# A change to a kernel

A Trainium2 kernel in raw Bass. Each change is traced through the code before it is run; then its result is given, and at the end why.

## The inputs

The reference program's inputs, by name, type and shape:

~~~text
x: float32 [1250, 512]
src: int32 [20000]
dst: int32 [20000]
node_vec1: float32 [1250, 1]
L0_gnn_W1: float32 [128, 512]
L0_gnn_b1: float32 [128]
L0_gnn_W2: float32 [64, 128]
L0_gnn_b2: float32 [64]
L0_gnn_Wd1: float32 [128, 64]
L0_gnn_bd1: float32 [128]
L0_gnn_Wd2: float32 [256, 128]
L0_gnn_bd2: float32 [256]
L0_gnn_Wd3: float32 [512, 256]
L0_gnn_bd3: float32 [512]
L1_gnn_f_w1: float32 [64, 16]
L1_gnn_f_b1: float32 [16]
L1_gnn_f_w2: float32 [16, 16]
L1_gnn_f_b2: float32 [16]
L1_gnn_s1_w: float32 [4, 16, 512]
L1_gnn_s1_b: float32 [4, 512]
L1_gnn_b1_w: float32 [4, 16, 512]
L1_gnn_b1_b: float32 [4, 512]
L1_gnn_wq: float32 [4, 512, 512]
L1_gnn_bq: float32 [4, 512]
L1_gnn_wk: float32 [4, 512, 512]
L1_gnn_bk: float32 [4, 512]
L1_gnn_wv: float32 [4, 512, 512]
L1_gnn_bv: float32 [4, 512]
L1_gnn_wo: float32 [4, 512, 512]
L1_gnn_bo: float32 [4, 512]
L1_gnn_s2_w: float32 [4, 16, 512]
L1_gnn_s2_b: float32 [4, 512]
L1_gnn_b2_w: float32 [4, 16, 512]
L1_gnn_b2_b: float32 [4, 512]
L1_gnn_m_w1: float32 [4, 512, 512]
L1_gnn_m_b1: float32 [4, 512]
L1_gnn_m_w2: float32 [4, 512, 512]
L1_gnn_m_b2: float32 [4, 512]
~~~

## The kernel

This version passes the check below. Parts that the changes do not touch are left out, as marked.

~~~python
from contextlib import ExitStack
import numpy as np
import concourse.bass as bass
from concourse import mybir
F32 = mybir.dt.float32
F32R = mybir.dt.float32r
BF16 = mybir.dt.bfloat16
F16 = mybir.dt.float16
I32 = mybir.dt.int32
ALU = mybir.AluOpType
ACT = mybir.ActivationFunctionType
N = 1250
NT = 10
R = N // NT
E = 20000
D = 512
KT = D // 128
EPS = 1e-5
BLOCKS, HEADS = 4, 4
# ... lines 20 to 32 left out
NOISE = 16
# ... lines 34 to 41 left out
def identity(pool, zeroed, done, t):
    pool.memset(t, 0.0).then_inc(zeroed, 1)
    pool.wait_ge(zeroed, 1)
    pool.affine_select(out=t, in_=t, compare_op=ALU.not_equal, fill=1.0, base=0,
                       pattern=[[-1, 128]], channel_multiplier=1).then_inc(done, 1)
def count_edges(nc, src, dst, counts, onehot_a, scratch):
    ctx = ExitStack()
    with ctx:
        def sb(name, shape, dt):
            return ctx.enter_context(nc.sbuf_tensor(name, shape, dt))
        def sem(name):
            return ctx.enter_context(nc.semaphore(name))
# ... lines 54 to 65 left out
        edges_in, ids_in, counts_zero = sem("edges_in"), sem("ids_in"), sem("counts_zero")
        prep, group_copied, onehots_ready = sem("prep"), sem("group_copied"), sem("onehots_ready")
        ps_filled, ps_drained = sem("ps_filled"), sem("ps_drained")
        parts_ready, parts_added = sem("parts_ready"), sem("parts_added")
        H1 = 313
        split = [(0, H1), (H1, HALF - H1)]
        with nc.Block() as block:
            @block.sync
            def _(sp):
# ... lines 75 to 77 left out
            def _(pool):
# ... lines 79 to 85 left out
            def _(v):
# ... lines 87 to 98 left out
                def onehots(half, first, pair):
                    for k, of in enumerate((ends[:, 0, :], ends[:, 1, :], weight[:, :])):
                        v.tensor_copy(now[:, k, half * GT:(half + 1) * GT],
                                      of[:, bass.ds(first, GT)]).then_inc(group_copied, 1)
# ... lines 103 to 130 left out
            def _(pe):
# ... lines 132 to 144 left out
            def _(act):
                with act.Fori(0, GROUPS // 2) as p:
                    for half in range(2):
                        for m in range(NT):
# ... lines 149 to 152 left out
                            act.activation(packed[:, k % 2, H1:HALF], ps[0:R, k % 4, 1, 0:HALF - H1],
                                           ACT.Copy).then_inc(ps_drained, 1)
def row_stats(v, x, i, stats, mean_var, done, count):
    v.bn_stats(stats[:, i, :], x[:, i, :]).then_inc(done, 1)
    v.wait_ge(done, count + 1)
    v.bn_aggr(mean_var[:, i, :], stats[:, i, :]).then_inc(done, 1)
def gcn_layer(nc, x_in, w1, b1, w2, b2, wd1, bd1, wd2, bd2, wd3, bd3, x_keep, x, counts, logc, ident):
# ... lines 160 to 162 left out
    with ctx:
        def sb(name, shape, dt=F32):
            return ctx.enter_context(nc.sbuf_tensor(name, shape, dt))
        def sem(name):
            return ctx.enter_context(nc.semaphore(name))
# ... lines 168 to 183 left out
        eps_col = sb("eps_col", [R, 1])
# ... lines 185 to 189 left out
        x_loaded, w_loaded, b_loaded = sem("x_loaded"), sem("w_loaded"), sem("b_loaded")
        ones_in, zeroed, ident_in = sem("ones_in"), sem("ident_zeroed"), sem("ident_in")
        stats_done, sqrt_done, rstd_done, h_ready = sem("stats_done"), sem("sqrt_done"), sem("rstd_done"), sem("h_ready")
        d_filled, d_drained = sem("d_filled"), sem("d_drained")
        a_filled, a_drained = sem("a_filled"), sem("a_drained")
        deg_ready, deg_sqrt, dinv_ready = sem("deg_ready"), sem("deg_sqrt"), sem("dinv_ready")
        t_sum, t_ready = sem("t_sum"), sem("t_ready")
        x_biased, x1_ready, x1_stored = sem("x_biased"), sem("x1_ready"), sem("x1_stored")
        log_in, log_done, log_masked = sem("log_in"), sem("log_done"), sem("log_masked")
# ... lines 199 to 205 left out
        for at, name in enumerate(["hw1", "agg1", "hw2", "agg2", "y3"]):
            d_jobs[name] = NT + 1 + at * NT
        with nc.Block() as block:
            @block.sync
            def _(sp):
# ... lines 211 to 225 left out
            def _(pool):
                pool.memset(ones[:, :], 1.0).then_inc(ones_in, 1)
                pool.memset(eps_col[:, :], EPS).then_inc(ones_in, 1)
                identity(pool, zeroed, ident_in, ident)
                pool.wait_ge(b_loaded, 80)
                for i in range(NT):
                    pool.wait_ge(h_ready, i + 1)
                    pool.tensor_tensor(xb[:, i, :], xb[:, i, :], bd3b[:, :], ALU.add).then_inc(x_biased, 1)
            @block.vector
            def _(v):
# ... lines 236 to 282 left out
                for i in range(NT):
                    k = d_jobs["y3"] + i
                    v.wait_ge(d_filled, k + 1)
                    v.wait_ge(x_biased, i + 1)
# ... lines 287 to 298 left out
            def _(act):
# ... lines 300 to 305 left out
                def root(variance_count):
                    act.wait_ge(stats_done, variance_count)
                    act.activation(rstd[:, :], mean_var[:, :, 1], ACT.Sqrt, bias=eps_col[:, 0:1]).then_inc(sqrt_done, 1)
                def drain(k, out, rows, cols, func=ACT.Copy, bias=0.0):
                    act.wait_ge(a_filled, k + 1)
                    act.activation(out, psa[0:rows, k % 4, 0:cols], func, bias=bias).then_inc(a_drained, 1)
# ... lines 312 to 315 left out
                for c in range(MC):
                    drain(4 + c, wd3T[:, c, :], 128, D)
# ... lines 318 to 347 left out
            def _(pe):
# ... lines 349 to 387 left out
                def rows(job, srcT, w, width, tiles):
# ... lines 389 to 410 left out
                rows("hw1", lambda c: hT[:, c, :], lambda c: w1T[:, c, :], HID, KT)
# ... lines 412 to 415 left out
                rows("hw2", lambda c: rT[:, :], lambda c: w2T[:, :], LAT, 1)
# ... lines 417 to 420 left out
                for c, (at, n) in enumerate(CHUNKS):
# ... lines 422 to 426 left out
                for m in range(MC):
                    for c, (at, n) in enumerate(CHUNKS):
# ... lines 429 to 431 left out
                                  start=True, stop=True).then_inc(a_filled, 1)
                pe.wait_ge(a_drained, a_end)
# ... lines 434 to 439 stand in the diff
        nonlocal at
        s = "TU"[at % 2]
# ... lines 442 to 446 left out
    for g in range(PAIRS):
# ... lines 448 to 452 left out
TU_USES, V_SLOT, PART_SLOT, OUT_SLOT = turns()
# ... lines 454 to 456 left out
MLP_USES = {"A": 2, "B": 2, "T": 0, "U": 0}
BLOCK_USES = {s: HEADS_USES[s] + MLP_USES[s] for s in "ABTU"}
# ... lines 459 to 467 stand in the diff
    return b * BLOCK_USES[s] + (HEADS_USES[s] + u)
def score_slot(i):
    return ("B", 1 + i // 2) if i % 2 == 0 else ("A", 2 + i // 2)
def transformer(nc, noise, p, x_keep, out, x, logc, ident):
    ctx = ExitStack()
    with ctx:
        def sb(name, shape, dt=F32):
            return ctx.enter_context(nc.sbuf_tensor("c_" + name, shape, dt))
        def halves(name, shape):
            return sb(name + "h", shape, F32R), sb(name + "l", shape, F32R)
        def sem(name):
            return ctx.enter_context(nc.semaphore("c_" + name))
        def overlay(*tensors):
            with ExitStack() as scope:
                return [scope.enter_context(nc.sbuf_tensor("c_" + n, s, d)) for n, s, d in tensors]
        yTh, yTl = halves("yT", [128, KT, N])
# ... lines 484 to 486 left out
        stage = sb("stage", [128, D])
        mod_w = sb("mod_w", [128, 2, D], F32R)
        condh = sb("cond_parts", [128, N], F32R)
        bq, bk, bv = sb("bq", [DH, 1]), sb("bk", [DH, 1]), sb("bv", [DH, 1])
        row_bias, mb1 = sb("row_bias", [R, D]), sb("mb1", [128, KT])
        stats, mean_var = sb("stats", [R, NT, 6]), sb("mean_var", [R, NT, 2])
        rstd, shift, eps_col = sb("rstd", [R, NT]), sb("shift", [R, NT]), sb("eps_col", [R, 1])
        row_max, neg_max = sb("row_max", [R, NT]), sb("neg_max", [R, NT])
# ... lines 495 to 500 stand in the diff
        xn, yT_tile = (xn1, xn2), (yT1, yT2)
        angle, turn, turn_i, hidden, cond = overlay(
            ("angle", [2 * NFREQ, N], F32), ("turn", [2 * NFREQ, N], F32), ("turn_i", [2 * NFREQ, N], I32),
            ("hidden", [NOISE, N], F32), ("cond", [32, N], F32))
        probsTh, probsTl = halves("probsT", [R, NT, 2 * R])
        probs = sb("probs", [R, 2, N])
        qh, ql = halves("q", [DH, N])
        kh, kl = halves("k", [DH, N])
        vh, vl = halves("v", [R, NT, DH])
# ... lines 510 to 515 stand in the diff
                "U": ctx.enter_context(nc.psum_tensor("slot_U", [128, 512], F32))}
        filled = {s: sem(f"slot_{s}_filled") for s in "ABTU"}
        drained = {s: sem(f"slot_{s}_drained") for s in "ABTU"}
        staged, mod_staged, hi_split, lo_split = sem("staged"), sem("mod_staged"), sem("weight_hi"), sem("weight_lo")
        head_b_in, mlp_b_in, row_bias_in = sem("head_biases_in"), sem("mlp_bias_in"), sem("row_bias_in")
        product_filled, product_drained = sem("product_filled"), sem("product_drained")
        scale_filled, y_ready = sem("scale_filled"), sem("y_ready")
        stats_done, var_ready, root_done = sem("stats_done"), sem("var_ready"), sem("root_done")
        inv_root, shift_ready, xn_ready = sem("inv_root"), sem("shift_ready"), sem("xn_ready")
        x_biased, scaled = sem("x_biased"), sem("scaled")
        yT_filled, yT_taken, yT_lo, q_hi, k_hi, v_hi, probsT_hi, oT_hi, up_hi = (
            sem(n) for n in ("yT_filled", "yT_taken", "yT_lo", "q_hi", "k_hi", "v_hi", "probsT_hi", "oT_hi", "up_hi"))
        k_part, k_lo, up_relu = sem("k_part_filled"), sem("k_lo"), sem("up_relu")
        max_ready, probs_ready, inv_ready = sem("max_ready"), sem("probs_ready"), sem("inv_ready")
        x1_in, sum_ready, stored = sem("x1_in"), sem("sum_ready"), sem("stored")
        waits_passed = {nc.vector: sem("dve_waits_passed"), nc.sync: sem("sp_waits_passed")}
        product_banks = (slot["A"][0:R, 0:D], slot["A"][0:R, 512:512 + D])
        scale_banks = ((slot["A"][0:R, 1024:1024 + D], slot["B"][0:R, 0:D]),
# ... lines 534 to 540 stand in the diff
            return b * BLOCK_ITEMS + h * HEAD_ITEMS + (TOP_ITEMS + n)
        mlp_first = TOP_ITEMS + (HEADS - 1) * HEAD_ITEMS + LAST_ITEMS
# ... lines 543 to 554 stand in the diff
                    apart(sp)
                    sp.dma_start(stage[:, :] if t is None else t, w).then_inc(staged, 16)
                def head_matrix(b, h, n, name):
                    matrix(n, p[name].rearrange("b (k p) (h c) -> b h p k c", p=128, h=HEADS)[b, h],
                           stage[:, :].rearrange("p (k c) -> p k c", k=KT))
                def head_out_matrix(b, h, n):
                    matrix(n, p["wo"].rearrange("b (h c) n -> (b h) c n", h=HEADS)[b * HEADS + h])
                def head_biases(b, h):
                    for t, w in ((bq, p["bq"]), (bk, p["bk"]), (bv, p["bv"])):
                        w = w.rearrange("b (h c) -> (b h) c", h=HEADS)
                        sp.dma_start(t[:, :], w[bass.ds(b * HEADS + h, 1)].rearrange("a c -> c a"))\
                            .then_inc(head_b_in, 16)
# ... lines 567 to 574 stand in the diff
                    with nc.allow_non_contiguous_dma(reason="a bias of 512 by columns"):
                        sp.dma_start(mb1[:, :], p["m_b1"].rearrange("b (k p) -> b p k", p=128)[b])\
                            .then_inc(mlp_b_in, 16)
                    for n, name in enumerate(("wq", "wk", "wv")):
                        head_matrix(b, 0, item(b, 2 + n), name)
                def body(b, last):
                    with sp.Fori(0, HEADS - 1) as h:
                        head_out_matrix(b, h, head_item(b, h, 0))
                        for n, name in enumerate(("wq", "wk", "wv")):
                            head_matrix(b, h + 1, head_item(b, h, 1 + n), name)
                        sp.wait_ge(drained["A"], in_head("A", b, h, 2) + 1)
                        apart(sp)
                        sp.wait_ge(drained["B"], in_head("B", b, h, 1) + 1)
                        apart(sp)
                        head_biases(b, h + 1)
                    head_out_matrix(b, HEADS - 1, head_item(b, HEADS - 1, 0))
                    mod_weights(b, head_item(b, HEADS - 1, 1), "s2_w", "s2_b")
                    mod_weights(b, head_item(b, HEADS - 1, 2), "b2_w", "b2_b")
# ... lines 593 to 604 stand in the diff
                        for s in "AB":
# ... lines 606 to 613 stand in the diff
                body(BLOCKS - 1, True)
                for s in "AB":
                    sp.wait_ge(drained[s], in_mlp(s, BLOCKS - 1, 0) + 1)
                sp.dma_start(logc[:, :, 0:D], x_keep.rearrange("(t p) d -> p t d", p=R)).then_inc(x1_in, 16)
# ... lines 618 to 623 left out
            def _(pool):
                for s in "ABTU":
                    pool.sem_inc(drained[s], 1)
                pool.sem_inc(lo_split, 1)
                def lo(n, dest, hi):
# ... lines 629 to 639 stand in the diff
                def flat(t):
                    return t[:, :, :].rearrange("p k c -> p (k c)")
                qkv = ((wqh, wql), (wkh, wkl), (wvh, wvl))
                def norm(b, ln, between):
                    for i in range(NT):
                        pool.wait_ge(yT_taken, b * 2 * NT + (ln * NT + i + 1))
                        cols = slice(i * R, (i + 1) * R)
# ... lines 647 to 652 stand in the diff
                    if i == 0:
                        pool.wait_ge(row_bias_in, b * 32 + (16 * ln + 16))
                    pool.wait_ge(xn_ready, b * 2 * NT + (ln * NT + i + 1))
                    pool.tensor_tensor(x[:, i, :], x[:, i, :], row_bias[:, :], ALU.add).then_inc(x_biased, 1)
                    pool.wait_ge(x_biased, b * 2 * NT + (ln * NT + i + 1))
                def top_weights(b, n):
                    if n < len(qkv):
                        lo(item(b, 2 + n), flat(qkv[n][1]), flat(qkv[n][0]))
# ... lines 661 to 667 stand in the diff
                        for n, (h_, l_) in enumerate(qkv):
                            lo(head_item(b, h, 1 + n), flat(l_), flat(h_))
                    lo(head_item(b, HEADS - 1, 0), wol[:, :], woh[:, :])
# ... lines 671 to 685 stand in the diff
                            add_bias(b + 1, 0, i)
                mod_lo(0, 0)
                mod_lo(1, 1)
                norm(0, 0, lambda n: top_weights(0, n))
                for i in range(NT):
                    add_bias(0, 0, i)
# ... lines 692 to 695 left out
            def _(v):
                def norm(b, ln, add):
                    for t in range(NT + 2):
                        if t < NT:
# ... lines 700 to 702 left out
                            v.wait_ge(stats_done, b * 2 * NT + (ln * NT + t + 1))
                            apart(v)
                            v.bn_aggr(mean_var[:, t, :], stats[:, t, :]).then_inc(var_ready, 1)
                        i = t - 1
                        if 0 <= i < NT:
                            n = b * 2 * NT + (ln * NT + i + 1)
# ... lines 709 to 714 left out
                        if i >= 0:
                            n = b * 2 * NT + (ln * NT + i + 1)
                            y = xn[ln][:, i % XN, :]
                            scale, bias = scale_banks[i % 2]
                            v.wait_ge(scale_filled, n)
                            v.wait_ge(xn_ready, n)
                            v.scalar_tensor_tensor(y, scale, 1.0, y, ALU.add, ALU.mult).then_inc(scaled, 1)
                            v.wait_ge(scaled, n)
                            v.tensor_tensor(y, y, bias, ALU.add).then_inc(y_ready, 1)
                def add_out(b, i):
                    v.wait_ge(product_filled, b * 2 * NT + (i + 1))
                    v.scalar_tensor_tensor(x[:, i, :], product_banks[i % 2], inv_sum[:, i:i + 1], x[:, i, :],
# ... lines 727 to 732 stand in the diff
                    v.wait_ge(product_drained, b * 2 * NT + (NT + i + 1))
                def scores(b, h, i):
# ... lines 735 to 739 left out
                    apart(v)
                    v.tensor_tensor_reduce(out=probs[:, i % 2, :], in0=slot[s][0:R, 0:N], in1=logc[:, i, :],
# ... lines 742 to 746 left out
                def transposed(b, h, i, f):
# ... lines 748 to 750 left out
                    dest = (slice(0, R), slice(j, j + m), slice(i % 2 * R, (i % 2 + 1) * R))
                    v.tensor_tensor(probsTl[dest], slot[s][0:R, 0:m * R].rearrange("p (j n) -> p j n", j=m),
                                    probsTh[dest].bitcast(F32), ALU.subtract).then_inc(drained[s], 1)
                def k_low(b, h, c):
                    at, n = CHUNKS[c]
                    v.wait_ge(k_hi, b * HEADS * 3 + h * 3 + (c + 1))
                    v.scalar_tensor_tensor(kl[:, at:at + n], slot["A"][:, at:at + n], bk[:, 0:1],
                                           kh[:, at:at + n].bitcast(F32), ALU.add, ALU.subtract)\
                        .then_inc(k_lo if c < 2 else drained["A"], 1)
                def v_low(b, h, f):
# ... lines 761 to 763 left out
                    v.tensor_tensor(vl[:, j:j + m, :], slot[s][0:R, 0:m * DH].rearrange("p (j c) -> p j c", j=m),
                                    vh[:, j:j + m, :].bitcast(F32), ALU.subtract).then_inc(drained[s], 1)
                def head_out(b, h, g):
                    s, u = OUT_SLOT[g]
                    v.wait_ge(oT_hi, b * HEADS * PAIRS + h * PAIRS + (g + 1))
                    cols = slice(g * 2 * R, (g + 1) * 2 * R)
                    v.tensor_tensor(oTl[:, cols], slot[s][:, 0:2 * R], oTh[:, cols].bitcast(F32),
# ... lines 771 to 780 left out
                def head(b, h):
                    n = b * HEADS + h
                    v.wait_ge(q_hi, n + 1)
                    v.scalar_tensor_tensor(ql[:, :], slot["B"][:, 0:N], bq[:, 0:1], qh[:, :].bitcast(F32),
# ... lines 785 to 793 left out
                    for g in range(PAIRS):
# ... lines 795 to 798 left out
                        if g + 1 < PAIRS:
# ... lines 800 to 802 left out
                        if g + 1 < PAIRS:
# ... lines 804 to 808 left out
                    head_out(b, h, PAIRS - 1)
                    v.wait_ge(inv_ready, 2 * n + 2)
                    v.wait_ge(x_biased, b * 2 * NT + NT)
                def body(b, last):
# ... lines 813 to 817 left out
                    for m in range(KT):
                        s = "AB"[m % 2]
# ... lines 820 to 826 stand in the diff
                with v.Fori(0, BLOCKS - 1) as b:
                    body(b, False)
                body(BLOCKS - 1, True)
                v.wait_ge(x1_in, 16)
                for i in range(NT):
                    add_down(BLOCKS - 1, i)
# ... lines 833 to 849 stand in the diff
                    for t in range(NT + 3):
                        if t < NT:
                            act.wait_ge(var_ready, b * 2 * NT + (ln * NT + t + 1))
                            act.activation(rstd[:, t:t + 1], mean_var[:, t, 1:2], ACT.Sqrt, bias=eps_col[:, 0:1])\
                                .then_inc(root_done, 1)
                        i = t - 1
                        if 0 <= i < NT:
                            act.wait_ge(shift_ready, b * 2 * NT + (ln * NT + i + 1))
                            act.activation(xn[ln][:, i % XN, :], x[:, i, :], ACT.Identity, bias=shift[:, i:i + 1],
                                           scale=rstd[:, i:i + 1]).then_inc(xn_ready, 1)
                        i = t - 3
                        if i >= 0:
                            act.wait_ge(yT_filled, b * 2 * NT + (ln * NT + i + 1))
                            yT_i = slot["TU"[i % 2]][:, 0:KT * R].rearrange("p (k n) -> p k n", k=KT)
                            act.activation(yTh[:, :, i * R:(i + 1) * R], yT_i, ACT.Copy)
                            if i >= 2:
                                act.wait_ge(yT_lo, b * 2 * NT + (ln * NT + i - 1))
                            act.activation(yT_tile[ln][:, i % 2], yT_i, ACT.Copy).then_inc(yT_taken, 1)
                            if i % 2 == 1:
                                between(i // 2)
                def exponentials(b, h, i):
                    n = b * HEADS * NT + h * NT + i
                    act.wait_ge(max_ready, n + 1)
                    act.activation(probs[:, i % 2, :], probs[:, i % 2, :], ACT.Exp, bias=neg_max[:, i:i + 1],
                                   scale=QSCALE, accum_out=row_sum[:, i:i + 1]).then_inc(probs_ready, 1)
                def transposed(b, h, i, f):
# ... lines 876 to 878 left out
                    act.activation(probsTh[0:R, j:j + m, i % 2 * R:(i % 2 + 1) * R],
                                   slot[s][0:R, 0:m * R].rearrange("p (j n) -> p j n", j=m), ACT.Copy)\
                        .then_inc(probsT_hi, 1)
                def head_out(b, h, g):
                    s, u = OUT_SLOT[g]
                    act.wait_ge(filled[s], in_head(s, b, h, u) + 1)
                    act.activation(oTh[:, g * 2 * R:(g + 1) * 2 * R], slot[s][:, 0:2 * R], ACT.Copy)\
# ... lines 886 to 894 left out
                def v_high(b, h, f):
# ... lines 896 to 898 left out
                    act.activation(vh[:, j:j + m, :], slot[s][0:R, 0:m * DH].rearrange("p (j c) -> p j c", j=m),
                                   ACT.Copy).then_inc(v_hi, 1)
                def head(b, h, weights):
# ... lines 902 to 915 left out
                    for g in range(PAIRS):
# ... lines 917 to 920 left out
                        if g + 1 < PAIRS:
# ... lines 922 to 924 left out
                        if g + 1 < PAIRS:
                            exponentials(b, h, 2 * g + 2)
                        transposed(b, h, 2 * g + 1, 2)
                        if g + 1 < PAIRS:
                            exponentials(b, h, 2 * g + 3)
                    head_out(b, h, PAIRS - 1)
# ... lines 931 to 934 left out
                def mlp_weights(b, n):
                    before = 3 + (HEADS - 1) * HEAD_ITEMS + 1
                    matrix_hi(b, before + n, (w1h if n < KT else w2h)[:, n % KT, :])
                def last_head_weights(b, g):
                    if g == 0:
                        matrix_hi(b, 0, woh[:, :], HEADS - 1)
                    elif g < 3:
                        mod_hi(b, g + 1)
                def body(b, last):
                    with act.Fori(0, HEADS - 1) as h:
                        act.wait_ge(head_b_in, b * HEADS * 48 + h * 48 + 48)
                        head(b, h, lambda g: matrix_hi(b, g, (woh[:, :], flat(wqh), flat(wkh), flat(wvh))[g], h))
                    act.wait_ge(head_b_in, b * HEADS * 48 + HEADS * 48)
# ... lines 948 to 953 stand in the diff
                        act.activation(slot[s][:, 0:N], slot[s][:, 0:N], ACT.Relu, bias=mb1[:, m:m + 1])\
# ... lines 955 to 964 stand in the diff
                mod_hi(0, 1)
                norm(0, 0, lambda n: top_weights(0, n))
# ... lines 967 to 970 left out
            def _(pe):
# ... lines 972 to 978 left out
                def weights_split(n):
                    pe.wait_ge(lo_split, n + 2)
                def norm(b, ln, product_tile):
                    for t in range(NT + 3):
# ... lines 983 to 985 left out
                        if 0 <= i < NT:
                            if i >= 2:
                                pe.wait_ge(y_ready, b * 2 * NT + (ln * NT + i - 1))
                            rows = condh[:, i * R:(i + 1) * R]
                            scale, bias = scale_banks[i % 2]
                            pe.matmul(scale, rows, mod_w[:, 0, :], start=True, stop=True)
                            pe.matmul(bias, rows, mod_w[:, 1, :], start=True, stop=True).then_inc(scale_filled, 1)
                        i = t - 3
                        if i >= 0:
                            s = "TU"[i % 2]
                            pe.wait_ge(y_ready, b * 2 * NT + (ln * NT + i + 1))
                            if i >= 2:
                                pe.wait_ge(yT_taken, b * 2 * NT + (ln * NT + i - 1))
                            elif ln == 1:
                                free(s, in_mlp(s, b, 0))
                            for k in range(KT):
                                last = pe.transpose(slot[s][:, k * R:(k + 1) * R],
# ... lines 1003 to 1014 left out
                def scores(b, h, i, c):
# ... lines 1016 to 1019 left out
                    rows = slice(i * R, (i + 1) * R)
# ... lines 1021 to 1050 left out
                def out_tile(b, h, ps, i):
# ... lines 1052 to 1054 left out
                    rows = slice(i * R, (i + 1) * R)
                    return product(ps, (oTh[:, rows], oTl[:, rows]), (woh[:, :], wol[:, :]), True, True)
                def down_tile(ps, i):
                    rows = slice(i * R, (i + 1) * R)
# ... lines 1059 to 1062 left out
                def into_bank(n, i, tile):
                    if i >= 2:
                        pe.wait_ge(product_drained, n + (i - 1))
                    tile(product_banks[i % 2], i).then_inc(product_filled, 1)
                def head(b, h):
# ... lines 1068 to 1098 left out
                    weights_split(head_item(b, h, 0))
                def stage_done(b, ln):
                    pe.wait_ge(y_ready, b * 2 * NT + (ln * NT + NT))
                    pe.wait_ge(yT_lo, b * 2 * NT + (ln * NT + NT))
                def body(b, last):
                    with pe.Fori(0, HEADS - 1) as h:
                        head(b, h)
                        at = {"A": in_head("A", b, h, 7), "B": in_head("B", b, h, 6)}
                        for s, tiles in OUT_BATCHES:
# ... lines 1108 to 1110 left out
                            for c, i in enumerate(tiles):
                                end = out_tile(b, h, slot[s][0:R, c * 512:c * 512 + D], i)
# ... lines 1113 to 1116 left out
                    weights_split(head_item(b, HEADS - 1, 2))
# ... lines 1118 to 1120 left out
                    weights_split(item(b, mlp_first + KT - 1))
                    for m in range(KT):
                        s = "AB"[m % 2]
# ... lines 1124 to 1130 stand in the diff
                        for i in range(NT):
                            into_bank(b * 2 * NT + NT, i, down_tile)
                    else:
                        norm(b + 1, 0, lambda i: into_bank(b * 2 * NT + NT, i, down_tile))
                        stage_done(b + 1, 0)
                weights_split(1)
                norm(0, 0, None)
                stage_done(0, 0)
# ... lines 1139 to 1145 stand in the diff
            return ctx.enter_context(nc.sbuf_tensor("e_" + name, shape, dt))
        def sem(name):
            return ctx.enter_context(nc.semaphore("e_" + name))
        F2 = 2 * NFREQ
        ph, turns, turns_i, e = ph[:, :], turns[:, :], turns_i[:, :], e[:, :]
        freq, offset, start = sb("freq", [F2, 1]), sb("offset", [F2, 1]), sb("start", [F2, 1])
        fw1, fb1, fw2, fb2 = sb("fw1", [F2, NOISE]), sb("fb1", [NOISE, 1]), sb("fw2", [NOISE, NOISE]), sb("fb2", [NOISE, 1])
        neg_fb1 = sb("neg_fb1", [NOISE, 1])
        loaded, consts, step = sem("cond_loaded"), sem("cond_consts"), sem("cond_step")
        sin_done, z_done, e_done, silu_done, c_done = (sem(n) for n in ("sin_done", "z_done", "e_done", "silu_done", "c_done"))
        with nc.Block() as block:
            @block.sync
            def _(sp):
                sp.dma_start(ph, broadcast_rows(noise.rearrange("n a -> (n a)"), F2)).then_inc(loaded, 16)
# ... lines 1160 to 1164 left out
            def _(pool):
                for half in range(2):
                    at = slice(half * NFREQ, (half + 1) * NFREQ)
                    pool.iota(freq[at, :], pattern=[[0, 1]], base=1, channel_multiplier=1,
                              allow_small_or_imprecise_dtypes=True).then_inc(consts, 1)
                    pool.memset(offset[at, :], 0.25 * half).then_inc(consts, 1)
# ... lines 1171 to 1177 stand in the diff
                                   base=-NOISE, pattern=[[0, N]], channel_multiplier=1).then_inc(consts, 1)
            @block.vector
            def _(v):
# ... lines 1181 to 1185 left out
                v.wait_ge(consts, 10)
                v.wait_ge(loaded, 80)
                link(v.tensor_scalar(freq[:, :], freq[:, :], float(np.float32(TWO_PI / 16)), None, ALU.mult))
                link(v.tensor_scalar(ph, ph, freq[:, 0:1], None, ALU.mult))
                link(v.tensor_scalar(turns, ph, float(1 / TWO_PI), offset[:, 0:1], ALU.mult, ALU.add))
                link(v.tensor_copy(turns_i, turns))
                link(v.tensor_copy(turns, turns_i))
                for part in (PI_A, PI_B, PI_C):
                    link(v.scalar_tensor_tensor(ph, turns, -part, ph, ALU.mult, ALU.add))
                link(v.tensor_scalar(ph, ph, start[:, 0:1], None, ALU.add))
                link(v.tensor_scalar(ph, ph, PI_MAX, -PI_MAX, ALU.min, ALU.max))
# ... lines 1197 to 1200 left out
                v.scalar_tensor_tensor(e, slot["A"][0:NOISE, 0:N], fb1[:, 0:1], e, ALU.add, ALU.mult)\
                    .then_inc(silu_done, 1)
                v.wait_ge(c_done, 1)
                link(v.tensor_scalar(cond[0:NOISE, :], slot["B"][0:NOISE, 0:N], fb2[:, 0:1], None, ALU.add))
                for q in (0, 1):
                    link(v.tensor_copy(condh[32 * q:32 * q + 32, :], cond[0:32, :]))
                for q in (2, 3):
                    link(v.tensor_tensor(condh[32 * q:32 * q + 32, :], cond[0:32, :],
                                         condh[0:32, :].bitcast(F32), ALU.subtract))
            @block.scalar
            def _(act):
                act.wait_ge(step, 11)
                act.activation(ph, ph, ACT.Sin).then_inc(sin_done, 1)
# ... lines 1214 to 1217 left out
            def _(pe):
                pe.wait_ge(loaded, 80)
                for w, src, ps, before, after in ((fw1, ph, slot["A"], sin_done, z_done),
                                                  (fw2, e, slot["B"], silu_done, c_done)):
                    pe.wait_ge(before, 1)
# ... lines 1223 to 1232 left out
        def sb(name, shape, dt=F32):
            return ctx.enter_context(nc.sbuf_tensor(name, shape, dt))
# ... lines 1235 to 1260 left out
~~~

## The check

Each version is built for the chip and then run in the instruction-level simulator with its race detector on. The run must end, and the outputs must be finite and agree with the reference within bounds. A version can fail by a data race, a semaphore race, a deadlock, NaN or inf, wrong values, a read of memory that it has not written, or a refusal by the build. The simulator fills memory that was never written with NaN and refuses most reads of bytes that still belong to an earlier tile.

## Change 1, to the kernel above

~~~diff
--- before.py
+++ after.py
@@ -434,6 +434,7 @@
                 rows("y3", lambda c: y2T[:, c, :], lambda c: wd3T[:, c, :], D, MC)
 PAIRS = NT // 2
 XN = 3
+BIASED = 4
 def turns():
     uses, v_parts, parts, outs, at = {"T": 0, "U": 0}, [], {}, {}, 0
     def take():
@@ -459,9 +460,14 @@
 OUT_BATCHES = [("A", (0, 1, 2)), ("B", (3, 4, 5)), ("A", (6, 7)), ("B", (8, 9))]
 TOP_ITEMS, HEAD_ITEMS, LAST_ITEMS, MLP_ITEMS = 5, 4, 3, 2 * KT
 BLOCK_ITEMS = TOP_ITEMS + (HEADS - 1) * HEAD_ITEMS + LAST_ITEMS + MLP_ITEMS
-MOD_FROM = 6
-def mlp_place(n, last):
-    return n if last or n < MOD_FROM else 2 * n - MOD_FROM + 1
+def mlp_order(last):
+    order = [("w", n) for n in range(2 * KT)]
+    if not last:
+        order.insert(PAIRS, ("mod", 0))
+        order.insert(PAIRS + 3, ("mod", 1))
+    return order
+def mlp_place(kind, n, last):
+    return mlp_order(last).index((kind, n))
 def in_head(s, b, h, u):
     return b * BLOCK_USES[s] + h * HEAD_USES[s] + u
 def in_mlp(s, b, u):
@@ -495,6 +501,8 @@
         row_sum, inv_sum = sb("row_sum", [R, NT]), sb("inv_sum", [R, NT])
         uph, upl, w1h, w1l, w2h, w2l = overlay(*((n, [128, KT, N], F32R) for n in ("uph", "upl")),
                                                *((n, [128, KT, D], F32R) for n in ("w1h", "w1l", "w2h", "w2l")))
+        _, _, _, stage2 = overlay(("before4", [128, KT, N], F32), ("before5", [128, KT, N], F32),
+                                  ("before6", [128, 4 * KT, D], F32), ("stage2", [128, D], F32))
         _, _, xn1, yT1 = overlay(("before1", [128, KT, N], F32), ("before2", [128, KT, N], F32),
                                  ("xn1", [R, XN, D], F32), ("yT1", [128, 2, KT, R], F32))
         _, xn2, yT2 = overlay(("before3", [128, KT, N], F32), ("xn2", [R, XN, D], F32), ("yT2", [128, 2, KT, R], F32))
@@ -510,6 +518,7 @@
         vT, = overlay(("vT", [DH, N], F32))
         oTh, oTl = halves("oT", [DH, N])
         woh, wol = halves("wo", [DH, D])
+        sb("stage2_end", [128, 120])
         slot = {"A": ctx.enter_context(nc.psum_tensor("slot_A", [128, 3 * 512], F32)),
                 "B": ctx.enter_context(nc.psum_tensor("slot_B", [128, 3 * 512], F32)),
                 "T": ctx.enter_context(nc.psum_tensor("slot_T", [128, 512], F32)),
@@ -534,7 +543,7 @@
                        (slot["B"][0:R, 512:512 + D], slot["B"][0:R, 1024:1024 + D]))
         def apart(engine):
             engine.sem_inc(waits_passed[engine], 1)
-        embed_noise(nc, noise, p, cond, condh, stage, eps_col, slot, angle, turn, turn_i, hidden)
+        embed_noise(nc, noise, p, cond, condh, stage, stage2, eps_col, slot, angle, turn, turn_i, hidden)
         def item(b, n):
             return b * BLOCK_ITEMS + n
         def head_item(b, h, n):
@@ -543,12 +552,12 @@
         with nc.Block() as block:
             @block.sync
             def _(sp):
-                def mod_weights(b, n, w, bias):
+                def mod_weights(b, n, w, bias, t=stage):
                     sp.wait_ge(lo_split, n + 1)
                     apart(sp)
                     for c in range(4):
-                        sp.dma_start(stage[32 * c:32 * c + NOISE, :], p[w][b]).then_inc(mod_staged, 16)
-                        sp.dma_start(stage[32 * c + NOISE:32 * c + NOISE + 1, :], p[bias][bass.ds(b, 1)])\
+                        sp.dma_start(t[32 * c:32 * c + NOISE, :], p[w][b]).then_inc(mod_staged, 16)
+                        sp.dma_start(t[32 * c + NOISE:32 * c + NOISE + 1, :], p[bias][bass.ds(b, 1)])\
                             .then_inc(mod_staged, 16)
                 def matrix(n, w, t=None):
                     sp.wait_ge(lo_split, n + 1)
@@ -567,8 +576,8 @@
                 def row_biases(b, name):
                     sp.dma_start(row_bias[:, :], p[name][bass.ds(b, 1)].to_broadcast([R, D]))\
                         .then_inc(row_bias_in, 16)
-                def mod1(b, n, c):
-                    mod_weights(b, n, ("s1_w", "b1_w")[c], ("s1_b", "b1_b")[c])
+                def mod1(b, n, c, t):
+                    mod_weights(b, n, ("s1_w", "b1_w")[c], ("s1_b", "b1_b")[c], t)
                 def top(b):
                     row_biases(b, "bo")
                     head_biases(b, 0)
@@ -593,12 +602,18 @@
                     sp.wait_ge(x_biased, b * 2 * NT + NT)
                     apart(sp)
                     row_biases(b, "m_b2")
-                    for n in range(2 * KT):
-                        k = n % KT
-                        matrix(item(b, mlp_first + mlp_place(n, last)),
-                               p["m_w1" if n < KT else "m_w2"][b, k * 128:(k + 1) * 128, :])
-                        if not last and 5 <= n < 7:
-                            mod1(b + 1, item(b, mlp_first + mlp_place(n, last) + 1), n - 5)
+                    order = mlp_order(last)
+                    for at, (kind, n) in enumerate(order):
+                        if kind == "w":
+                            before = at - 1 if at > 0 and order[at - 1][0] == "mod" else at
+                            k = n % KT
+                            matrix(item(b, mlp_first + before),
+                                   p["m_w1" if n < KT else "m_w2"][b, k * 128:(k + 1) * 128, :])
+                        else:
+                            if n == 0:
+                                sp.wait_ge(product_filled, b * 2 * NT + NT)
+                                apart(sp)
+                            mod1(b + 1, item(b, mlp_first + (mlp_place("mod", 0, last) + 1 if n else 0)), n, stage2)
                     if not last:
                         sp.wait_ge(x_biased, b * 2 * NT + 2 * NT)
                         apart(sp)
@@ -606,8 +621,8 @@
                             sp.wait_ge(drained[s], in_mlp(s, b, 2) + 1)
                             apart(sp)
                         top(b + 1)
-                mod1(0, 0, 0)
-                mod1(0, 1, 1)
+                mod1(0, 0, 0, stage)
+                mod1(0, 1, 1, stage)
                 top(0)
                 with sp.Fori(0, BLOCKS - 1) as b:
                     body(b, False)
@@ -629,11 +644,11 @@
                     pool.wait_ge(hi_split, n + 1)
                     pool.tensor_tensor(dest, stage[:, :], hi.bitcast(F32), ALU.subtract).then_inc(lo_split, 1)
                     pool.wait_ge(lo_split, n + 2)
-                def mod_lo(n, c):
+                def mod_lo(n, c, t=stage):
                     pool.wait_ge(hi_split, n + 1)
                     for q in (1, 3):
                         rows = slice(32 * q, 32 * q + NOISE + 1)
-                        last = pool.tensor_tensor(mod_w[rows, c, :], stage[rows, :],
+                        last = pool.tensor_tensor(mod_w[rows, c, :], t[rows, :],
                                                   mod_w[rows, c, :].bitcast(F32), ALU.subtract)
                     last.then_inc(lo_split, 1)
                     pool.wait_ge(lo_split, n + 2)
@@ -647,6 +662,8 @@
                         pool.tensor_tensor(yTl[:, :, cols], yT_tile[ln][:, i % 2], yTh[:, :, cols].bitcast(F32),
                                            ALU.subtract).then_inc(yT_lo, 1)
                         pool.wait_ge(yT_lo, b * 2 * NT + (ln * NT + i + 1))
+                        if ln == 1 and i < BIASED:
+                            add_bias(b, 1, i)
                         if i % 2 == 1:
                             between(i // 2)
                 def add_bias(b, ln, i):
@@ -661,7 +678,7 @@
                 def mlp_weights(b, n, last):
                     k = n % KT
                     h_, l_ = (w1h, w1l) if n < KT else (w2h, w2l)
-                    lo(item(b, mlp_first + mlp_place(n, last)), l_[:, k, :], h_[:, k, :])
+                    lo(item(b, mlp_first + mlp_place("w", n, last)), l_[:, k, :], h_[:, k, :])
                 def body(b, last):
                     with pool.Fori(0, HEADS - 1) as h:
                         lo(head_item(b, h, 0), wol[:, :], woh[:, :])
@@ -671,15 +688,16 @@
                     mod_lo(head_item(b, HEADS - 1, 1), 0)
                     mod_lo(head_item(b, HEADS - 1, 2), 1)
                     norm(b, 1, lambda n: mlp_weights(b, n, last))
-                    i = 0
-                    for n in range(PAIRS, 2 * KT):
-                        mlp_weights(b, n, last)
-                        if not last and 5 <= n < 7:
-                            mod_lo(item(b, mlp_first + mlp_place(n, last) + 1), n - 5)
-                        for _ in range(4):
-                            if i < NT:
-                                add_bias(b, 1, i)
-                                i += 1
+                    done = BIASED
+                    for at, (kind, n) in enumerate(mlp_order(last)[PAIRS:]):
+                        if kind == "w":
+                            mlp_weights(b, n, last)
+                            if done < NT:
+                                add_bias(b, 1, done)
+                                add_bias(b, 1, done + 1)
+                                done += 2
+                        else:
+                            mod_lo(item(b, mlp_first + PAIRS + at), n, stage2)
                     if not last:
                         norm(b + 1, 0, lambda n: top_weights(b + 1, n))
                         for i in range(NT):
@@ -727,6 +745,7 @@
                                            ALU.mult, ALU.add).then_inc(product_drained, 1)
                     v.wait_ge(product_drained, b * 2 * NT + (i + 1))
                 def add_down(b, i):
+                    v.wait_ge(x_biased, b * 2 * NT + (NT + i + 1))
                     v.wait_ge(product_filled, b * 2 * NT + (NT + i + 1))
                     v.tensor_tensor(x[:, i, :], x[:, i, :], product_banks[i % 2], ALU.add)\
                         .then_inc(product_drained, 1)
@@ -820,7 +839,6 @@
                         v.wait_ge(up_hi, b * KT + (m + 1))
                         v.tensor_tensor(upl[:, m, :], slot[s][:, 0:N], uph[:, m, :].bitcast(F32), ALU.subtract)\
                             .then_inc(drained[s], 1)
-                    v.wait_ge(x_biased, b * 2 * NT + 2 * NT)
                     if not last:
                         norm(b + 1, 0, lambda i: add_down(b, i))
                 norm(0, 0, None)
@@ -833,17 +851,17 @@
                     v.tensor_tensor(x[:, i, :], x[:, i, :], logc[:, i, 0:D], ALU.add).then_inc(sum_ready, 1)
             @block.scalar
             def _(act):
-                def hi(n, dest, loads, sem_in):
+                def hi(dest, loads, sem_in, t=stage):
                     act.wait_ge(sem_in, loads)
-                    act.activation(dest, stage[:, :], ACT.Copy).then_inc(hi_split, 1)
+                    act.activation(dest, t[:, :], ACT.Copy).then_inc(hi_split, 1)
                 matrices = BLOCK_ITEMS - 4
                 def matrix_hi(b, n, dest, h=None):
                     count = b * matrices * 16 + (16 * (n + 1))
                     if h is not None:
                         count = b * matrices * 16 + h * HEAD_ITEMS * 16 + (16 * (3 + n + 1))
-                    hi(None, dest, count, staged)
-                def mod_hi(b, n):
-                    hi(None, mod_w[:, n % 2, :], b * 4 * 128 + 128 * (n + 1), mod_staged)
+                    hi(dest, count, staged)
+                def mod_hi(b, n, t=stage):
+                    hi(mod_w[:, n % 2, :], b * 4 * 128 + 128 * (n + 1), mod_staged, t)
                 def flat(t):
                     return t[:, :, :].rearrange("p k c -> p (k c)")
                 def norm(b, ln, between):
@@ -948,6 +966,7 @@
                     head(b, HEADS - 1, lambda g: last_head_weights(b, g))
                     norm(b, 1, lambda n: mlp_weights(b, n))
                     act.wait_ge(mlp_b_in, b * 16 + 16)
+                    order = mlp_order(last)
                     for m in range(KT):
                         s = "AB"[m % 2]
                         act.wait_ge(filled[s], in_mlp(s, b, m // 2) + 1)
@@ -955,10 +974,11 @@
                             .then_inc(up_relu, 1)
                         act.wait_ge(up_relu, b * KT + (m + 1))
                         act.activation(uph[:, m, :], slot[s][:, 0:N], ACT.Copy).then_inc(up_hi, 1)
-                        if PAIRS + m < 2 * KT:
-                            mlp_weights(b, PAIRS + m)
-                        if not last and m < 2:
-                            mod_hi(b + 1, m)
+                        for kind, n in (order[PAIRS:PAIRS + 2], order[PAIRS + 2:PAIRS + 3], order[PAIRS + 3:], [])[m]:
+                            if kind == "w":
+                                mlp_weights(b, n)
+                            else:
+                                mod_hi(b + 1, n, stage2)
                     if not last:
                         norm(b + 1, 0, lambda n: top_weights(b + 1, n))
                 mod_hi(0, 0)
@@ -1124,7 +1144,7 @@
                         free(s, in_mlp(s, b, m // 2))
                         cols = slice(m * 128, (m + 1) * 128)
                         wide(s, lambda k: (w1h[:, k, cols], w1l[:, k, cols]), yT)
-                    weights_split(item(b, mlp_first + mlp_place(2 * KT - 1, last)))
+                    weights_split(item(b, mlp_first + len(mlp_order(last)) - 1))
                     for s in "AB":
                         free(s, in_mlp(s, b, 2))
                     if last:
@@ -1139,7 +1159,7 @@
                 with pe.Fori(0, BLOCKS - 1) as b:
                     body(b, False)
                 body(BLOCKS - 1, True)
-def embed_noise(nc, noise, p, cond, condh, stage, eps_col, slot, ph, turns, turns_i, e):
+def embed_noise(nc, noise, p, cond, condh, stage, stage2, eps_col, slot, ph, turns, turns_i, e):
     ctx = ExitStack()
     with ctx:
         def sb(name, shape, dt=F32):
@@ -1171,7 +1191,8 @@
                     pool.memset(start[at, :], float(np.pi / 2) * half).then_inc(consts, 1)
                     pool.wait_ge(consts, 3 * half + 3)
                 pool.memset(eps_col[:, :], EPS).then_inc(consts, 1)
-                pool.memset(stage[:, :], 0.0).then_inc(consts, 1)
+                pool.memset(stage[:, :], 0.0)
+                pool.memset(stage2[:, :], 0.0).then_inc(consts, 1)
                 pool.memset(cond[:, :], 0.0).then_inc(consts, 1)
                 pool.wait_ge(consts, 9)
                 pool.affine_select(out=cond[:, :], in_=cond[:, :], compare_op=ALU.not_equal, fill=1.0,
~~~

### Trace

Step 1. Hunks in order.
- `BIASED = 4` is added.
- `mlp_order` and the new `mlp_place` replace `MOD_FROM`; they set the item indices for `lo_split`.
- `overlay(... stage2)` adds a [128, 512] F32 view of SBUF.
- `sb("stage2_end", [128, 120])` adds 480 B per partition.
- `embed_noise` takes `stage2`; `mod_weights` and `mod1` take a target `t`.
- The SP weight loop is rebuilt, with a new wait on `product_filled`.
- Pool: `mod_lo` takes `t`, `norm` calls `add_bias` for i < 4, and the tail loop is rebuilt.
- DVE: `add_down` waits on `x_biased` per row; the whole-batch wait is removed.
- ACT: `hi` and `mod_hi` take `t`; the loop over m uses slices of the order.
- PE: the expression for the `weights_split` index changes.
- `embed_noise` zeroes `stage2`; the `stage` memset loses its increment.

Step 2. Where does `stage2` lie? Offsets count from the stack top after `inv_sum`. The placeholders are 20000 + 20000 + 4*4*512*4 = 32768, so `stage2` is [72768, 74816). `w2l` ends at 72768, so the MLP weights do not touch it. `xn1`/`yT1` end at 50144 and `cond` at 25000.

The permanent tensors from the same base, with DH = 128 and the sizes unrounded:
- `probsT` pair 20000; `probs` to 30000.
- q pair to 40000; k pair to 50000.
- v pair (5120 each) to 60240; the `vT` overlay takes nothing.
- oT pair to 70240.
- `woh` [70240, 72288); `wol` [72288, 74336); `stage2_end` [74336, 74816).

So on the unrounded sizes `stage2` shares 1568 B with the tail of `wol` and the rest with the unused pad, which ends exactly where `stage2` does. Rounding each size up to 32 B would move `wol` by about 200 B at most; `woh` would still end below 72768.

Step 3. Space, within a few KiB of the limit. Visible or implied tensors: logc 50000, x 20480, ident 512, yT pair 40000, six qkv weights 12288 (declared in unseen lines, sizes inferred), stage 2048, mod_w 4096, condh 5000, row_bias 2048, small ones about 600. That is about 137070, plus 74816, or 211890. `embed_noise` adds about 150, giving 212040 against about 208 KiB. It fits on these figures by under 1 KiB, with unseen declarations as a residual risk.

Step 4. Can SP write `stage2` while `wol` is live? Its readers are PE's `out_tile` products. SP runs `sp.wait_ge(product_filled, b * 2 * NT + NT)` before mod 0; for b = 0 that is 10, the tenth output product. Only PE increments it, and matmuls complete in order, so earlier heads' products are done too. The last Pool write of `wol` is `lo(head_item(b, HEADS - 1, 0), ...)`, an item before `mlp_first`. `mod_weights` waits `lo_split >= item(b, 20) + 1`, and with the initial increment this means all earlier items are finished.

Step 5. Can the next write of `wol` hit a live `stage2`? Pool writes it in head 0 of block b+1. Pool's own `mod_lo` for mod 1 ended with `pool.wait_ge(lo_split, n + 2)`, and it began after `hi_split`, hence after ACT's read. Ordered.

Step 6. Do the rows never loaded matter? DMAs fill rows 32c to 32c+16. Rows 17 to 31 of each quadrant were zeroed by the memset, but now hold `wol` residue in 1568 B of each row. ACT's `t[:, :]` copies all 128 rows into `mod_w`. The matmul's other operand is `condh`: `pool.memset(cond[:, :], 0.0)` and a fill at row 16 leave rows 17 to 31 zero, and quadrants 2 and 3 get 0 - 0. `wol` is a finite difference written on all 128 partitions, and the pad columns stay zero. Finite times zero adds nothing, so neither NaN nor an unwritten read arises.

Step 7. Order tables. Not last: w0..w4, mod0, w5, w6, mod1, w7, which are indices 0..9. `mlp_first` = 20 and `BLOCK_ITEMS` = 28, so index 8 is item(b+1, 0) and index 9 is item(b+1, 1); `top` begins with 2. Last: w0..w7, indices 0..7.

Pool: w0..w4 in `norm`, then `order[5:]` with item 20 + 5 + at; w5, w6, w7 get 6, 7, 9. This is the sequence of `lo_split`.

ACT: m = 0 does mod0, w5; m = 1 does w6; m = 2 does mod1, w7; m = 3 nothing. Last: w5, w6, then w7. Each agrees with Pool's order, so `hi_split` counts match.

Step 8. SP reuse of `stage`. w5 at 6 follows a mod, so before = 5: it waits until w4 was split. w6 at 7 waits for w5. w7 at 9 uses 8: w6 split. mod1 waits index 6, meaning mod0 split, so `stage2` is free. The next wq waits item(b+1, 2), after w7. `mod_staged` rises 128 per matrix, and mod1's loads cannot start before mod0 is consumed, so no partial sums mix.

Step 9. Can the new SP wait deadlock? At mod0, SP has issued m_b2 and w0..w4, which are all the loads that ACT's and Pool's `norm(b, 1)` need. The ten products precede or sit within PE's norm (the call is in unseen lines); the down products can come only after the MLP. They need no load that SP still holds, so the wait clears. The PE's later `weights_split` asks for index 9, or 7 in the last block, both produced.

Step 10. Is `mod_w` still read when ACT overwrites it? mod0 comes after `act.wait_ge(filled[s], ...)` for m = 0, which PE signals after its norm matmuls. mod1 is later.

Step 11. Early `add_bias(b, 1, i)`. Does it alter x before xn is taken? It waits `xn_ready` at b*20 + 10 + i + 1, and statistics of that row precede it through `shift_ready`. At i = 0 it waits `row_bias_in` 32 for b = 0; SP issues m_b2 before w0, after `x_biased` reached 10, which Pool met earlier. Rows 0..3 are done in norm, then 4,5 / 6,7 / 8,9 after w5, w6, w7: ten in both orders, with no index past 9.

Step 12. The removed DVE wait. `add_down` now waits b*20 + 10 + i + 1; Pool adds rows in ascending order, so count i+1 means row i. The last block calls `add_down` too. Each carries its wait, and i = 9 asks b*20 + 20, as the old one did. SP still waits for 20 before replacing `row_bias`.

Step 13. `embed_noise` counts: 6 + eps 7 + stage2 8 + cond 9, then 10; `wait_ge(consts, 9)` still holds. Does the unsignalled `stage` memset race with SP's loads? The Trainium skill's GPSIMD page says each core takes the next instruction only after its own share of the previous one, and completion needs all eight cores. So the `stage2` increment implies that `stage` was written on every core.

Step 14. Weighing. No fault was found. The riskiest access is SP's write of `stage2` over the tail of `wol`; `sp.wait_ge(product_filled, b * 2 * NT + NT)` together with the `lo_split` wait closes it. The zero rows of `cond` close the residue. What remains is the thin space margin. The forecast is that the version passes.

Verdict before the run: it passes the check (chance of passing: 87 in 100).

### Result

The version read memory that it had not written, or went out of bounds.

~~~text
RuntimeError: Attempt to read data for sbuf tensor c_stage2 (id: 84) accessed memory that's potentially conflicting with
  - c_wol (line 481, 
~~~

## Trying a fix

The message, cut after "line 481,", refuses a read through c_stage2 (id 84) of bytes tied to c_wol; line 481 is given for c_wol. By the trace's unrounded layout, `wol` is [72288, 74336) and `stage2` [72768, 74816), so they share the tail of `wol` in every partition. The start-up memset comes before Pool writes `wol`. Later SP reloads only rows 32c to 32c+16, but `hi`, called by `mod_hi(b + 1, n, stage2)`, reads `t[:, :]`. Rows 17 to 31 of each quadrant therefore still belong to `wol`; a zero factor in `condh` does not make that read legal. The repair tried here is to read only rows loaded through `stage2`. Moving it clear of `wol` would exceed the space estimate. `mod_lo` already limits its rows, and the `stage` path shares no bytes with `wol`.

~~~diff
--- before.py
+++ after.py
@@ -862,5 +862,13 @@
                     hi(dest, count, staged)
                 def mod_hi(b, n, t=stage):
-                    hi(mod_w[:, n % 2, :], b * 4 * 128 + 128 * (n + 1), mod_staged, t)
+                    count = b * 4 * 128 + 128 * (n + 1)
+                    if t is stage:
+                        hi(mod_w[:, n % 2, :], count, mod_staged)
+                    else:
+                        act.wait_ge(mod_staged, count)
+                        for q in range(4):
+                            rows = slice(32 * q, 32 * q + NOISE + 1)
+                            last = act.activation(mod_w[rows, n % 2, :], t[rows, :], ACT.Copy)
+                        last.then_inc(hi_split, 1)
                 def flat(t):
                     return t[:, :, :].rearrange("p k c -> p (k c)")
~~~

The four copies read exactly the seventeen rows per quadrant that the DMAs fill. The other rows of `mod_w` keep finite values from earlier full copies out of `stage` and meet zero rows of `condh`. One `hi_split` increment follows the last copy, so counts and space are unchanged. The remaining risks are the detector's view of the three unsignalled copies, which follow a pattern already used for `yTh`, and a second fault hidden by this one. Chance of passing: 83 in 100.

The patched version passed the check.

The run confirms that the full-row read of `stage2` was the refused one. The patch cures it: no bytes of `wol` are read through `stage2`, and all ten order items stay; the version was not run on a chip. The price is four ACT copies where one stood. Zeroing all of `stage2` after the tenth output product and before the loads would be another place to mend. The start-up memset of `stage2` now looks unneeded, but that was not tested.

## Why change 1 failed

The deciding rule is the check's: most reads of bytes that still belong to an earlier tile are refused, whatever their values. Before the change the modulation weights came through `stage`, a tensor of its own that start-up zeroed whole and that shared no bytes with `wol`, so a read of all 128 rows was allowed. By the code only the checker objects to the residue: rows 17 to 31 of each quadrant of `condh` are zero and the residue is finite, so the products vanish. A chip was not run.

The trace in hindsight. Step 6 went wrong. It stated that rows 17 to 31 "now hold `wol` residue in 1568 B of each row" (the unrounded figure), and that ACT's `t[:, :]` "copies all 128 rows", then closed with "Finite times zero adds nothing, so neither NaN nor an unwritten read arises." It assumed that harmless values satisfy the check, whose last sentence also refuses most reads of bytes of an earlier tile.

Step 14 repeated the error with "The zero rows of `cond` close the residue." Steps 4 and 5 ordered the accesses correctly, but an ordered reload of seventeen rows per quadrant leaves the shared bytes of the other rows as `wol` wrote them. The patched version leaves that order as it was and passes.

The item indices 0 to 9 hold, and the space margin left open in step 3 caused no refusal: the version built and ran.

To carry over. When a staging buffer is laid over another tensor, compare the rows that each reload writes with the rows that each reader takes: an initial memset no longer covers the difference once the other tensor has been written, and the check refuses most such reads even where zeros make the values harmless.
